# Earlier tail schedule for the last batch's first half, and earlier softmax sums for block 30

A Trainium2 kernel in raw Bass, reviewed for correctness before it was run.

## The reference

~~~python
import numpy as np
import jax
import jax.numpy as jnp
def _softmax(x, axis=-1):
    return jax.nn.softmax(x, axis=axis)
def _gelu(x):
    return jax.nn.gelu(x, approximate=True)
def _silu(x):
    return jax.nn.silu(x)
def _sigmoid(x):
    return jax.nn.sigmoid(x)
def _layernorm(x, axis=-1, eps=1e-05):
    m = jnp.mean(x, axis=axis, keepdims=True)
    v = jnp.var(x, axis=axis, keepdims=True)
    return (x - m) / jnp.sqrt(v + eps)
def _scatter_add(tgt, idx, src, axis=0):
    return tgt.at[idx].add(src)
def _segment_sum(src, seg, n):
    return jax.ops.segment_sum(src, seg, n)
kernel_name = 'mk_seq_postln_d1_jaxref_r4_5e6651'
def setup_inputs(seed: int=0):
    np.random.seed(seed)
    _w = jnp.asarray
    def _L0_attn_setup():
        import math
        import jax, jax.numpy as jnp
        import numpy as np
        B, S, DIM, HEADS = (1, 512, 256, 16)
        HEAD_DIM = DIM // HEADS
        key = jax.random.key(seed)
        ks = jax.random.split(key, 6)
        scale = DIM ** (-0.5)
        x = jax.random.normal(ks[0], (B, S, DIM), jnp.float32)
        wq = jax.random.normal(ks[1], (DIM, DIM), jnp.float32) * scale
        wk = jax.random.normal(ks[2], (DIM, DIM), jnp.float32) * scale
        wv = jax.random.normal(ks[3], (DIM, DIM), jnp.float32) * scale
        wo = jax.random.normal(ks[4], (DIM, DIM), jnp.float32) * scale
        pope_bias = -jax.random.uniform(ks[5], (HEADS, HEAD_DIM), jnp.float32) * 3.0
        return {'x': x, 'wq': wq, 'wk': wk, 'wv': wv, 'wo': wo, 'pope_bias': pope_bias}
    _L0_attn_in = _L0_attn_setup()
    def _L0_ffn_setup():
        import math
        import jax, jax.numpy as jnp
        import numpy as np
        D_MODEL = 256
        D_HIDDEN = 1024
        N_EXPERTS = 8
        TOP_K = 2
        CAPACITY_FACTOR = 1.25
        key = jax.random.key(seed)
        ks = jax.random.split(key, 8)
        s = 0.02
        x = jax.random.normal(ks[0], (4, 512, D_MODEL), dtype=jnp.float32)
        router_w = jax.random.normal(ks[1], (D_MODEL, N_EXPERTS), dtype=jnp.float32) * s
        router_b = jnp.zeros((N_EXPERTS,), dtype=jnp.float32)
        w1 = jax.random.normal(ks[2], (N_EXPERTS, D_MODEL, D_HIDDEN), dtype=jnp.float32) * s
        b1 = jnp.zeros((N_EXPERTS, D_HIDDEN), dtype=jnp.float32)
        w2 = jax.random.normal(ks[3], (N_EXPERTS, D_HIDDEN, D_MODEL), dtype=jnp.float32) * s
        b2 = jnp.zeros((N_EXPERTS, D_MODEL), dtype=jnp.float32)
        return {'x': x, 'router_w': router_w, 'router_b': router_b, 'w1': w1, 'b1': b1, 'w2': w2, 'b2': b2}
    _L0_ffn_in = _L0_ffn_setup()
    _d = {'L0_attn_x': _L0_attn_in['x'], 'L0_attn_wq': _L0_attn_in['wq'], 'L0_attn_wk': _L0_attn_in['wk'], 'L0_attn_wv': _L0_attn_in['wv'], 'L0_attn_wo': _L0_attn_in['wo'], 'L0_attn_pope_bias': _L0_attn_in['pope_bias'], 'L0_ffn_router_w': _L0_ffn_in['router_w'], 'L0_ffn_router_b': _L0_ffn_in['router_b'], 'L0_ffn_w1': _L0_ffn_in['w1'], 'L0_ffn_b1': _L0_ffn_in['b1'], 'L0_ffn_w2': _L0_ffn_in['w2'], 'L0_ffn_b2': _L0_ffn_in['b2']}
    _x0 = _d['L0_attn_x']
    _d['L0_attn_x'] = jax.random.normal(jax.random.fold_in(jax.random.key(seed), 1), (4, 1024, 256), dtype=_x0.dtype)
    del _x0
    return _d
def reference(L0_attn_x, L0_attn_wq, L0_attn_wk, L0_attn_wv, L0_attn_wo, L0_attn_pope_bias, L0_ffn_router_w, L0_ffn_router_b, L0_ffn_w1, L0_ffn_b1, L0_ffn_w2, L0_ffn_b2):
    def _L0_attn_ref(x, wq, wk, wv, wo, pope_bias):
        import math
        import jax, jax.numpy as jnp
        import numpy as np
        B, S, DIM, HEADS = (1, 512, 256, 16)
        HEAD_DIM = DIM // HEADS
        B_, S_, C = x.shape
        H = HEADS
        D = C // H
        q = jnp.einsum('bsc,oc->bso', x, wq).reshape(B_, S_, H, D).transpose(0, 2, 1, 3)
        k = jnp.einsum('bsc,oc->bso', x, wk).reshape(B_, S_, H, D).transpose(0, 2, 1, 3)
        v = jnp.einsum('bsc,oc->bso', x, wv).reshape(B_, S_, H, D).transpose(0, 2, 1, 3)
        inv_freqs = 10000.0 ** (-(jnp.arange(D, dtype=jnp.float32) / D))
        pos = jnp.arange(S_, dtype=jnp.float32)
        freqs = pos[:, None] * inv_freqs[None, :]
        bias = jnp.clip(pope_bias, -2.0 * math.pi, 0.0)
        freqs_with_bias = freqs[None, :, :] + bias[:, None, :]
        q_mag = jax.nn.softplus(q)
        k_mag = jax.nn.softplus(k)
        qp = freqs[None, None, :, :]
        kp = freqs_with_bias[None, :, :, :]
        q_embed = jnp.stack([q_mag * jnp.cos(qp), q_mag * jnp.sin(qp)], axis=-1).reshape(B_, H, S_, 2 * D)
        k_embed = jnp.stack([k_mag * jnp.cos(kp), k_mag * jnp.sin(kp)], axis=-1).reshape(B_, H, S_, 2 * D)
        scores = jnp.einsum('bhsd,bhtd->bhst', q_embed, k_embed) / D ** 0.5
        attn = jax.nn.softmax(scores, axis=-1)
        out = jnp.einsum('bhst,bhtd->bhsd', attn, v)
        out = out.transpose(0, 2, 1, 3).reshape(B_, S_, C)
        return jnp.einsum('bsc,oc->bso', out, wo)
    def _L0_ffn_ref(x, router_w, router_b, w1, b1, w2, b2):
        import math
        import jax, jax.numpy as jnp
        import numpy as np
        D_MODEL = 256
        D_HIDDEN = 1024
        N_EXPERTS = 8
        TOP_K = 2
        CAPACITY_FACTOR = 1.25
        B, T, D = x.shape
        N = B * T
        E = N_EXPERTS
        capacity = max(1, math.ceil(N / E * CAPACITY_FACTOR))
        x_flat = x.reshape(N, D)
        logits = x_flat.astype(jnp.float32) @ router_w + router_b
        gates = jax.nn.softmax(logits, axis=-1)
        _, topk_idx = jax.lax.top_k(gates, TOP_K)
        expert_mask = jax.nn.one_hot(topk_idx, E, dtype=jnp.int32).sum(1)
        pos = jnp.cumsum(expert_mask, axis=0) - 1
        expert_mask = expert_mask * (pos < capacity)
        valid = expert_mask > 0
        pos_c = jnp.where(valid, pos, capacity)
        e_idx = jnp.broadcast_to(jnp.arange(E), (N, E))
        dispatched = x_flat[:, None, :] * valid[:, :, None].astype(x.dtype)
        buf = jnp.zeros((E, capacity + 1, D), x.dtype).at[e_idx.ravel(), pos_c.ravel()].add(dispatched.reshape(N * E, D))
        buf = buf[:, :capacity]
        h = jax.nn.gelu(jnp.einsum('ecd,edh->ech', buf, w1) + b1[:, None, :], approximate=False)
        out = jnp.einsum('ech,ehd->ecd', h, w2) + b2[:, None, :]
        pos_g = jnp.minimum(pos_c, capacity - 1)
        gathered = out[e_idx, pos_g]
        weights = (gates * valid).astype(x.dtype)
        y = jnp.einsum('ned,ne->nd', gathered, weights)
        return y.reshape(B, T, D)
    x = L0_attn_x
    x = _layernorm(x + _L0_attn_ref(x, L0_attn_wq, L0_attn_wk, L0_attn_wv, L0_attn_wo, L0_attn_pope_bias), axis=-1)
    x = _layernorm(x + _L0_ffn_ref(x, L0_ffn_router_w, L0_ffn_router_b, L0_ffn_w1, L0_ffn_b1, L0_ffn_w2, L0_ffn_b2), axis=-1)
    return x
_drawn_inputs = setup_inputs
def setup_inputs(seed=0):
    import zlib
    import numpy as np
    out = dict(_drawn_inputs(seed))
    spreads = {'L0_ffn_router_b': (0.0, 0.473), 'L0_ffn_b1': (0.0, 0.8), 'L0_ffn_b2': (0.0, 0.4)}
    factors = {}
    for name, (base, spread) in spreads.items():
        noise = np.random.default_rng([zlib.crc32(name.encode()), seed]).standard_normal(out[name].shape)
        drawn = base * np.exp(spread * noise) if base else spread * noise
        out[name] = jnp.asarray(drawn.astype(out[name].dtype))
    for name, factor in factors.items():
        out[name] = (out[name] * factor).astype(out[name].dtype)
    return out
~~~

## The kernel before

This version passed the check below.

Parts that the change does not touch are left out, as marked.

~~~python
from contextlib import ExitStack
import concourse.bass as bass
from concourse import mybir
F32 = mybir.dt.float32
F32R = mybir.dt.float32r
BF16 = mybir.dt.bfloat16
I32 = mybir.dt.int32
ALU = mybir.AluOpType
ACT = mybir.ActivationFunctionType
AX = mybir.AxisListType
P = 128
BATCH, SEQ, DIM, HEADS = 4, 1024, 256, 16
HD = DIM // HEADS
EXPERTS, HIDDEN = 8, 1024
TOKENS = BATCH * SEQ
CAP = -(-TOKENS * 5 // (EXPERTS * 4))
SLOTS = EXPERTS * CAP
EPS = 1e-5
PI = 3.1415927410125732
KC = DIM // P
TB = SEQ // P
GH = 4
GROUPS = HEADS // GH
HALF = SEQ // 2
STEPS = 2 * TB
NG = BATCH * GROUPS
NSTEP = NG * STEPS
ROWS = 3 * 2 * HD
BOUND = 60.0
ST = CAP // P
HK = HIDDEN // P
CH = CAP // 2
GATES = DIM
TOKEN = DIM + EXPERTS
WIDE = TOKEN + 1
OOB = 2 * SLOTS
def misc_schedule():
    at = {}
    def put(s, job):
        at.setdefault(s, []).append(job)
    for i in range(4):
        put(-14 + 3 * i, ("qk", 0, i))
        put(-10 + 3 * i, ("norms", 0, i))
        put(-13 + 3 * i, ("v", 0, i))
    put(-1, ("count", 0))
    for grp in range(0, NG - 2, 2):
        c, s0 = grp // 2 + 1, STEPS * grp
        for i in range(4):
            put(s0 + (1, 5, 9, 13)[i], ("qk", c, i))
            put(s0 + (6, 10, 14, 18)[i], ("norms", c, i))
        put(s0 + 19, ("count", c))
        if grp % GROUPS == 2:
            for i in range(4):
                put(s0 + STEPS + (4, 7, 12, 15)[i], ("v", grp // GROUPS + 1, i))
    for u, (b, t0, t1) in enumerate(UNITS):
        s0, t, tiles = STEPS * GROUPS * (b + 1), TAIL[u], range(t0 // 2, t1 // 2)
        for n, i in enumerate(tiles):
            put(s0 + t["project"][n], ("project", u, i))
        for n, i in enumerate(tiles):
            put(s0 + t["turn"][n], ("turn", u, i))
        for n, i in enumerate(tiles):
            put(s0 + t["router"][n], ("router", u, i))
        put(s0 + t["place"], ("place", u))
    return at
UNITS = [(b, 0, TB) for b in range(BATCH - 1)] + [(BATCH - 1, 0, TB // 2), (BATCH - 1, TB // 2, TB)]
TAIL = [dict(project=(11, 12, 15, 16), rstd=17, norm=18, norm2=19, turn=(22, 24, 26, 27),
             router=(23, 25, 28, 29), exp=30, top=31, place=36)] * (BATCH - 1) + [
    dict(project=(-1, 0), rstd=1, norm=1, norm2=1, turn=(2, 3), router=(3, 4), exp=5, top=5, place=8),
    dict(project=(6, 7), rstd=8, norm=8, norm2=8, turn=(9, 10), router=(10, 11), exp=12, top=12,
         place=13)]
def build(nc, x_d, xT_d, wq_d, wk_d, wv_d, wo_d, bias_d, wr_d, br_d, w1_d, b1_d, w2_d, b2_d,
          trig_d, ident_d, tri_d, blocks_d, rev_d, base_d, blank_d, number_d, tile_d, out):
    jobs = misc_schedule()
    first, last = min(jobs), NSTEP + TAIL[-1]["place"] + 1
    number, n = {}, 0
    for s in range(first, last + 1):
        for job in jobs.get(s, ()):
            number[job] = n
            n += 1
    split_d = nc.dram_tensor("split_scratch", (2, BATCH, 2, HEADS, 2 * HD, SEQ), F32).ap()
    disp_d = nc.dram_tensor("dispatched", (SLOTS, WIDE), F32).ap()
    sum_d = nc.dram_tensor("sum_scratch", (TOKENS + CAP, DIM), F32).ap()
    with ExitStack() as both:
        sb2 = lambda name, shape, dt=F32: both.enter_context(nc.sbuf_tensor(name, shape, dt))
        ident = sb2("ident", [P, P])
        area_k = sb2("area_k", [P, KC * 2 * SEQ])
        area_q = sb2("area_q", [P, GH, SEQ], F32R)
        area_s = sb2("area_s", [P, 2 * 2 * 2 * HALF], F32R)
        areas = (area_k, area_q, area_s)
        attention(nc, jobs, number, first, last, x_d, xT_d, wq_d, wk_d, wv_d, wo_d, bias_d, wr_d,
                  br_d, trig_d, ident_d, tri_d, blocks_d, rev_d, base_d, blank_d, number_d, w1_d,
                  w2_d, split_d, disp_d, sum_d, ident, areas)
        experts(nc, w1_d, b1_d, w2_d, b2_d, tile_d, disp_d, sum_d, ident, areas, out)
def weight_views(areas):
    area_k, area_q, area_s = areas
    raw1 = area_k[:, 0:KC * HIDDEN].rearrange("p (k n) -> p k n", k=KC)
    raw2 = area_k[:, KC * HIDDEN:].rearrange("p (k n) -> p k n", k=HK)
    w1s = area_s[:].rearrange("p (s k n) -> p s k n", s=2, k=KC)
    w2s = area_q[:].rearrange("p (s a) n -> p s (a n)", s=2).rearrange("p s (k n) -> p s k n", k=HK)
    return raw1, raw2, w1s, w2s
def attention(nc, jobs, number, first, last, x_d, xT_d, wq_d, wk_d, wv_d, wo_d, bias_d, wr_d, br_d,
              trig_d, ident_d, tri_d, blocks_d, rev_d, base_d, blank_d, number_d, w1_d, w2_d,
              split_d, disp_d, sum_d, ident, areas):
    with ExitStack() as ctx:
        sb = lambda name, shape, dt=F32: ctx.enter_context(nc.sbuf_tensor(name, shape, dt))
        sem = lambda name: ctx.enter_context(nc.semaphore(name))
        area_k, area_q, area_s = areas
        qtrig = sb("qtrig", [P, 2, SEQ])[:]
        ktrig = area_k[:].rearrange("p (k t n) -> p k t n", k=KC, t=2)
        raw1, raw2, w1s, w2s = weight_views(areas)
        wqkv = sb("wqkv", [P, 3, KC, DIM])
        woT = sb("woT", [P, KC, DIM])
        wr = sb("wr", [P, KC, EXPERTS])
        br = sb("br", [P, EXPERTS])
        tri_f = sb("tri_f", [P, P])
        tri = sb("tri", [P, P], BF16)
        ones = sb("ones", [P, P], BF16)
        blocks_f = sb("blocks_f", [P, P])
        blocks = sb("blocks", [P, P], BF16)
        square = sb("square", [P, HALF], BF16)
        ones_col = sb("ones_col", [P, 1])
        rev = sb("rev", [P, TB, EXPERTS])
        slot_base = sb("slot_base", [P, TB, EXPERTS])
        blank = sb("blank", [P, WIDE])
        token_no = sb("token_no", [P, BATCH * TB])
        ang = sb("ang", [P, 6, KC])
        xT = sb("xT", [P, KC, SEQ])[:]
        raw = sb("raw", [P, HALF])
        soft = sb("soft", [P, HALF])
        emb = sb("emb", [P, 2, HALF])
# ... lines 131 to 134 left out
        over = sb("over", [P, 1])
        flags = sb("flags", [1, NG // 2], I32)
        qst = [area_q[0:ROWS + 1], sb("qst1", [ROWS + 1, GH, SEQ], F32R)[:]]
        kst = [sb(f"kst{i}", [ROWS + 1, GH, SEQ], F32R) for i in range(2)]
        val = [sb(f"val{i}", [P, TB, HEADS, HD + 1]) for i in range(2)]
        NPB, NSB = 4, 3
        prob = [sb(f"prob{i}", [P, 2 * HALF]) for i in range(NPB)]
        oraw = sb("oraw", [P, HALF])
        oden = sb("oden", [P, HALF])
        onorm = sb("onorm", [P, HALF])
        aT = sb("aT", [P, KC, SEQ])
        res = sb("res", [P, TB, WIDE])
        stats = sb("stats", [P, TB, 6])
        mv = sb("mv", [P, TB, 2])
        lnt = sb("lnt", [P, 5, TB])
        x1T = [sb(f"x1T{i}", [P, 2, KC, P]) for i in range(2)]
        rt = sb("rt", [P, 12, TB, EXPERTS])
        rs = sb("rs", [P, 16, TB])
        mask = sb("mask", [P, TB, EXPERTS], BF16)
        before = sb("before", [P, EXPERTS], BF16)
        scatter_idx = sb("scatter_idx", [P, 2, TB], I32)
        gmax = sb("gmax", [P, 2 * GH * TB])
        gneg = sb("gneg", [P, GH * TB])
        grow = sb("grow", [GH * TB, P], F32R)
        spsum = [ctx.enter_context(nc.psum_tensor(f"spsum{i}", [P, 2, HALF], F32)) for i in range(NSB)]
        opsum = ctx.enter_context(nc.psum_tensor("opsum", [P, HALF], F32))
        misc = ctx.enter_context(nc.psum_tensor("misc", [P, HALF], F32))
        s_bias, s_krow = sem("s_bias"), sem("s_krow")
        s_wqk, s_trig, s_wv = sem("s_wqk"), sem("s_trig"), sem("s_wv")
        s_setup, s_sums = sem("s_setup"), sem("s_sums")
        s_raw, s_hi = sem("s_raw"), sem("s_hi")
        s_const, s_xT, s_res, s_zero = sem("s_const"), sem("s_xT"), sem("s_res"), sem("s_zero")
        s_blank, s_w0, s_whi = sem("s_blank"), sem("s_w0"), sem("s_whi")
        s_chain = sem("s_chain")
        s_actchain = sem("s_actchain")
        s_angle, s_sin = sem("s_angle"), sem("s_sin")
        s_full, s_free = sem("s_misc_full"), sem("s_misc_free")
        s_abs, s_soft = sem("s_abs"), sem("s_soft")
        s_split = sem("s_split")
        s_half = sem("s_half")
        s_first = [sem(f"s_first{i}") for i in range(4)]
        s_store = [sem(f"s_store{i}") for i in range(4)]
        s_square, s_over, s_flag = sem("s_square"), sem("s_over"), sem("s_flag")
        s_fill = [sem(f"s_fill{i}") for i in range(2)]
        s_score, s_exp, s_pv = sem("s_score"), sem("s_exp"), sem("s_pv")
        s_ofree, s_norm, s_aT = sem("s_ofree"), sem("s_onorm"), sem("s_aT")
        s_var, s_rstd, s_x1 = sem("s_var"), sem("s_rstd"), sem("s_x1")
        s_logit, s_gexp, s_mask, s_idx = sem("s_logit"), sem("s_gexp"), sem("s_mask"), sem("s_idx")
        s_scat, s_x1d = sem("s_scat"), sem("s_x1d")
        g_full, g_free, g_row = sem("s_gen_full"), sem("s_gen_free"), sem("s_gen_row")
        GEN = 2 * GH * TB
        NCONST = 9
        block = ctx.enter_context(nc.Block())
        early = sum(len(jobs.get(s, ())) for s in range(first, 0))
        late = sum(len(jobs.get(s, ())) for s in range(first, NSTEP + 1))
        banks = [misc, *(b[:, 0, :] for b in spsum)]
        def bank(job):
            n = number[job]
            if n < early:
                return banks[n % len(banks)]
            return banks[(n - late) % len(banks)] if n >= late else misc
        def jobs_at(s):
            return jobs.get(s, ())
        def sums_at(s, part):
            if s == NSTEP:
                return 2 * NG - 1
            s -= (2, 6)[part]
            return s // TB - 1 if TB <= s < NSTEP and s % TB == 0 else None
        def tail_at(s, what):
            for u, (b, _, _) in enumerate(UNITS):
                if s == STEPS * GROUPS * (b + 1) + TAIL[u][what]:
                    return u
            return None
        def filled(eng, grp):
            if grp == 0:
                eng.wait_ge(s_half, 112)
            eng.wait_ge(s_fill[grp % 2], 112 * (grp // 2 + 1) - 16 * (grp % 2 == 0))
        def stored(eng, c, i):
            if c:
                eng.wait_ge(s_store[i], 32 * c)
            else:
                eng.wait_ge(s_first[i], 32)
        def store(eng, c, i):
            b, ct, qk, half = c // KC, c % KC, i % 2, i // 2
            u = 4 * c + i
            eng.wait_ge(s_hi, u + 1)
            eng.wait_ge(s_split, u + 1)
            for part in range(2):
                eng.dma_start(split_d[qk, b, part, 8 * ct:8 * ct + 8, :, HALF * half:HALF * (half + 1)]
                              .rearrange("h (d t) n -> (h d) t n", t=2),
                              split[u % 2][:, part].bitcast(F32)
                              ).then_inc(s_store[i] if c else s_first[i], 16)
        @block.sync
        def _(sp):
            sp.dma_start(ang[:, 0, :], bias_d).then_inc(s_bias, 16)
            sp.dma_start(wqkv[:, 0], wq_d).then_inc(s_wqk, 16)
            sp.dma_start(xT, xT_d[0]).then_inc(s_xT, 16)
            sp.dma_start(wqkv[:, 1], wk_d).then_inc(s_wqk, 16)
            sp.dma_start(qtrig, trig_d).then_inc(s_trig, 16)
            sp.dma_start(blank[:], blank_d).then_inc(s_blank, 16)
            sp.dma_start(wqkv[:, 2], wv_d).then_inc(s_wv, 16)
            sp.dma_start(woT[:], wo_d).then_inc(s_const, 16)
            sp.dma_start(wr[:], wr_d).then_inc(s_const, 16)
            sp.dma_start(br[:], br_d.to_broadcast((P, EXPERTS))).then_inc(s_const, 16)
            sp.dma_start(ident[:], ident_d).then_inc(s_const, 16)
            sp.dma_start(tri_f[:], tri_d).then_inc(s_const, 16)
            sp.dma_start(blocks_f[:], blocks_d).then_inc(s_const, 16)
            sp.dma_start(rev[:].rearrange("p t e -> p (t e)"), rev_d).then_inc(s_const, 16)
            sp.dma_start(token_no[:], number_d).then_inc(s_const, 16)
            sp.dma_start(slot_base[:].rearrange("p t e -> p (t e)"), base_d).then_inc(s_const, 16)
            sp.dma_start(res[:, :, 0:DIM], x_d[0]).then_inc(s_res, 16)
            def fill_half(n):
                for i in (2 * n, 2 * n + 1):
                    stored(sp, 0, i)
                cols = slice(HALF * n, HALF * (n + 1))
                for qk, stack, terms in ((0, qst, (0, 0, 1)), (1, kst, (0, 1, 0))):
                    for r, part in enumerate(terms):
                        sp.dma_start(stack[0][2 * HD * r:2 * HD * (r + 1), :, cols].bitcast(F32),
                                     split_d[qk, 0, part, 0:GH, :, cols].rearrange("h r n -> r h n")
                                     ).then_inc(s_fill[0] if n else s_half, 16)
            def fill(grp):
                b, h0, par = grp // GROUPS, GH * (grp % GROUPS), grp % 2
                for i in range(4):
                    stored(sp, grp // 2, i)
                if grp >= 2:
                    sp.wait_ge(s_score, 2 * STEPS * (grp - 1))
                for qk, stack, terms in ((0, qst, (0, 0, 1)), (1, kst, (0, 1, 0))):
                    for r, part in enumerate(terms):
                        sp.dma_start(stack[par][2 * HD * r:2 * HD * (r + 1)].bitcast(F32),
                                     split_d[qk, b, part, h0:h0 + GH].rearrange("h r n -> r h n")
                                     ).then_inc(s_fill[par], 16)
                zero_row(grp, s_fill[par])
# ... lines 267 to 281 left out
            def gather_heads(blk):
                b, g, qh = blk // (2 * GROUPS), blk // 2 % GROUPS, blk % 2
                sp.wait_ge(s_norm, blk + 1)
                if b and blk % (2 * GROUPS) == 0:
                    sp.wait_ge(s_full, number["project", b - 1, 3] + 1)
                for j in range(GH):
                    r = (g % 2) * GH * HD + HD * j
# ... lines 289 to 297 left out
            fill(1)
            for grp in range(NG):
                b = grp // GROUPS
                if grp:
                    gather_heads(2 * grp - 1)
                if 1 <= grp < NG - 1:
                    fill(grp + 1)
                if grp % GROUPS == 1 and b < BATCH - 1:
                    sp.wait_ge(s_full, number["qk", 2 * b + 1, 3] + 1)
                    sp.dma_start(xT, xT_d[b + 1]).then_inc(s_xT, 16)
                if grp % GROUPS == 3 and b:
                    sp.wait_ge(s_scat, 16 * 2 * TB * b)
                    sp.wait_ge(s_x1d, 16 * b)
                    sp.dma_start(res[:, :, 0:DIM], x_d[b]).then_inc(s_res, 16)
                gather_heads(2 * grp)
                if grp == NG - 2:
                    sp.wait_ge(s_hi, NG * 2)
                    sp.dma_start(raw1, w1_d[0].rearrange("(k p) n -> p k n", p=P)).then_inc(s_w0, 16)
                    sp.dma_start(raw2, w2_d[0].rearrange("(k p) n -> p k n", p=P)).then_inc(s_w0, 16)
            gather_heads(2 * NG - 1)
        @block.gpsimd
        def _(pool):
# ... lines 320 to 348 left out
            def scatter(u, tiles):
                for t in tiles:
                    for k in range(2):
                        pool.indirect_dma_start(
                            disp_d, bass.IndirectOffsetOnAxis(ap=scatter_idx[:, k, t:t + 1], axis=0),
                            res[:, t, :], None, bounds_check=SLOTS - 1,
                            oob_is_err=False).then_inc(s_scat, 16)
            def normalise(blk):
# ... lines 357 to 364 left out
            for s in range(first, last + 1):
# ... lines 366 to 368 left out
                if s == 4:
                    clear_slots()
                if s == NSTEP + 1:
                    weight_remainders()
                if (blk := sums_at(s, 1)) is not None:
                    normalise(blk)
                for u, (b, t0, t1) in enumerate(UNITS):
                    t = s - (STEPS * GROUPS * (b + 1) + TAIL[u]["place"])
                    if t == 0:
                        save(u)
                    if b < BATCH - 1 and t % 2 == 0 and t0 <= t // 2 < t1:
                        scatter(u, (t // 2,))
                    elif b == BATCH - 1 and t == 0:
                        scatter(u, range(t0, t1))
            pool.wait_ge(s_scat, 16 * 2 * TB * BATCH)
            pool.wait_ge(s_x1d, 16 * len(UNITS))
        @block.scalar
        def _(act):
# ... lines 387 to 403 left out
            def weight_halves():
                act.wait_ge(s_w0, 32)
                for i in range(4):
                    stored(act, NG // 2 - 1, i)
                act.copy(w1s[:, 0], raw1).then_inc(s_whi, 1)
                act.wait_ge(s_score, 2 * STEPS * (NG - 1))
                act.copy(w2s[:, 0], raw2).then_inc(s_whi, 1)
            def gates_exp(u):
# ... lines 412 to 414 left out
            for s in range(first, last + 1):
                if 0 <= s < NSTEP:
                    for u in (2 * s, 2 * s + 1):
                        act.wait_ge(s_score, u + 1)
# ... lines 419 to 422 left out
                for job in jobs_at(s - 1):
                    if job[0] == "qk":
                        softplus(4 * job[1] + job[2])
                if s == NSTEP:
                    weight_halves()
                if (u := tail_at(s, "rstd")) is not None:
                    rstd_guess(u)
                if (u := tail_at(s, "exp")) is not None:
                    gates_exp(u)
        @block.tensor
        def _(pe):
# ... lines 434 to 441 left out
            def run(job):
# ... lines 443 to 465 left out
                elif kind == "count":
                    pe.wait_ge(s_over, c + 1)
                    ins = pe.matmul(misc[0:1, 0:1], over[:], ones_col[:], start=True, stop=True)
                elif kind == "project":
                    b, _, t1 = UNITS[c]
                    pe.wait_ge(s_aT, 16 * GH * (2 * GROUPS * (b + 1) - (t1 < TB)))
                    pe.wait_ge(s_const, 16 * NCONST)
                    for t in range(2):
                        for k in range(KC):
                            tok = P * (2 * i + t)
                            ins = pe.matmul(misc[:, DIM * t:DIM * (t + 1)], aT[:, k, tok:tok + P],
                                            woT[:, k, :], start=k == 0, stop=k == KC - 1)
                elif kind == "turn":
                    pe.wait_ge(s_x1, c + 1)
                    for t in range(2):
                        for k in range(KC):
                            ins = pe.transpose(misc[:, P * (KC * t + k):P * (KC * t + k + 1)],
                                               res[:, 2 * i + t, P * k:P * (k + 1)], ident[:])
                elif kind == "router":
                    pe.wait_ge(s_free, number["turn", c, i] + 1)
                    for t in range(2):
                        for k in range(KC):
                            ins = pe.matmul(misc[:, EXPERTS * t:EXPERTS * (t + 1)], x1T[i % 2][:, t, k, :],
                                            wr[:, k, :], start=k == 0, stop=k == KC - 1)
                elif kind == "place":
                    pe.wait_ge(s_mask, c + 1)
                    _, t0, t1 = UNITS[c]
# ... lines 493 to 546 left out
            def values(s):
# ... lines 548 to 551 left out
                pe.wait_ge(s_exp, 2 * s + 2)
                if kt == 0 and s >= TB:
                    pe.wait_ge(s_ofree, s // TB)
                for j in range(GH):
# ... lines 556 to 559 left out
            for s in range(first, last + 1):
                if s == 0:
                    pe.wait_ge(s_free, early)
                    pe.wait_ge(s_krow, 2)
                if 0 <= s < NSTEP and s % STEPS == 0:
                    if s:
                        filled(pe, s // STEPS)
                    else:
                        pe.wait_ge(s_half, 112)
                    first_step(s // STEPS)
                    continue
                if s == TB // 2:
                    filled(pe, 0)
                if 0 <= s < NSTEP:
                    scores(s)
                for job in jobs_at(s):
                    run(job)
                if 0 < s <= NSTEP:
                    values(s - 1)
        @block.vector
        def _(dve):
# ... lines 581 to 593 left out
            link(dve.tensor_scalar(ang[:, 1, :], ang[:, 0, :], -2 * PI, 0.0, ALU.max, ALU.min))
            link(dve.tensor_scalar(ang[:, 1, :], ang[:, 1, :], PI, None, ALU.add))
            link(dve.scalar_tensor_tensor(ang[:, 2, :], ang[:, 1, :], -1.0, ang[:, 1, :], ALU.mult, ALU.min))
            tell(dve.tensor_scalar(ang[:, 2, :], ang[:, 2, :], PI / 2, None, ALU.add), s_angle)
            def key_angles(ct):
                if ct == 0:
                    dve.wait_ge(s_sin, 1)
                    link(dve.tensor_scalar(ang[:, 5, :], ang[:, 3, :], -1.0, None, ALU.mult))
                    link(dve.tensor_scalar(ang[:, 4, :], ang[:, 4, :], -1.0, None, ALU.mult))
                cosb, sinb, nsinb = ang[:, 4, ct:ct + 1], ang[:, 5, ct:ct + 1], ang[:, 3, ct:ct + 1]
                link(dve.tensor_scalar(ktrig[:, ct, 0, :], qtrig[:, 1, :], nsinb, None, ALU.mult))
                link(dve.scalar_tensor_tensor(ktrig[:, ct, 0, :], qtrig[:, 0, :], cosb,
                                              ktrig[:, ct, 0, :], ALU.mult, ALU.add))
                link(dve.tensor_scalar(ktrig[:, ct, 1, :], qtrig[:, 0, :], sinb, None, ALU.mult))
                link(dve.scalar_tensor_tensor(ktrig[:, ct, 1, :], qtrig[:, 1, :], cosb,
                                              ktrig[:, ct, 1, :], ALU.mult, ALU.add))
# ... lines 610 to 617 left out
            def split_unit(c, i):
# ... lines 619 to 623 left out
                tell(dve.scalar_tensor_tensor(raw[:], raw[:], 0.0, soft[:], ALU.max, ALU.add), s_raw)
                table = qtrig if qk == 0 else ktrig[:, ct]
                if u:
                    dve.wait_ge(s_split, u)
# ... lines 628 to 633 left out
            def read_out(job):
# ... lines 635 to 645 left out
                elif kind == "norms":
# ... lines 647 to 649 left out
                    if i == 3:
# ... lines 651 to 653 left out
                        link(dve.tensor_tensor(top2[:, 2:3], top2[:, 0:1], top2[:, 1:2], ALU.mult))
                        tell(dve.tensor_scalar(over[:], top2[:, 2:3], BOUND ** 2 * HD, None, ALU.is_gt),
                             s_over)
                elif kind == "count":
                    tell(dve.tensor_copy(flags[0:1, c:c + 1], misc[0:1, 0:1]), s_free)
                    tell_flag()
                elif kind == "project":
                    b, t0, t1 = UNITS[c]
                    if i == 0:
# ... lines 663 to 669 left out
                    if 2 * i + 2 == t1:
                        tell(dve.tensor_scalar(lnt[:, 0, t0:t1], mv[:, t0:t1, 1], EPS, None, ALU.add),
                             s_var)
                elif kind == "turn":
                    tell(dve.tensor_copy(x1T[i % 2][:].rearrange("p t k n -> p (t k n)"), misc[:]), s_free)
                elif kind == "router":
                    tell(dve.tensor_tensor(
                        rt[:, 0, 2 * i:2 * i + 2, :],
# ... lines 678 to 680 left out
                    if 2 * i + 2 == t1:
                        link(dve.tensor_reduce(rs[:, 0, t0:t1], rt[:, 0, t0:t1], AX.X, ALU.max))
                        tell(dve.tensor_tensor(rt[:, 1, t0:t1], rt[:, 0, t0:t1],
                                               wide(rs[:, 0, t0:t1], t1 - t0), ALU.subtract), s_logit)
                elif kind == "place":
                    _, t0, t1 = UNITS[c]
                    tell(dve.tensor_copy(rt[:, 6, t0:t1].rearrange("p t e -> p (t e)"),
# ... lines 688 to 691 left out
            def wide(a, n):
                return a.unsqueeze(2).to_broadcast((P, n, EXPERTS))
            def norm(u, part):
                _, t0, t1 = UNITS[u]
                half = (t1 - t0) // 2
                if part == 0:
                    link(dve.tensor_copy(res[:, t0:t1, TOKEN],
                                         token_no[:, TB * UNITS[u][0] + t0:TB * UNITS[u][0] + t1]))
                    dve.wait_ge(s_rstd, u + 1)
                    newton(dve, link, lnt[:, :, t0:t1])
                for t in range(t0 + part * half, t0 + (part + 1) * half):
                    ins = dve.tensor_scalar(res[:, t, 0:DIM], res[:, t, 0:DIM], mv[:, t, 0:1],
                                            lnt[:, 4, t:t + 1], ALU.subtract, ALU.mult)
                    if t < t1 - 1:
                        link(ins)
                if part == 1:
                    tell(ins, s_x1)
            def top_two(u):
# ... lines 710 to 726 left out
            def slots(u):
                b, t0, t1 = UNITS[u]
                T = slice(t0, t1)
# ... lines 730 to 737 left out
                for k in range(2):
                    link(dve.tensor_tensor(rt[:, 10 + k, T], rt[:, 4 + k, T], rt[:, 9, T], ALU.mult))
                if t0 == 0 and b:
                    dve.wait_ge(s_scat, 16 * 2 * TB * b)
                with nc.allow_low_precision(reason="whole numbers below 2 ** 24: exact"):
# ... lines 743 to 747 left out
            def read_outputs(blk):
# ... lines 749 to 751 left out
                tell(dve.tensor_copy(oraw[:], opsum[:]), s_ofree)
            def sums(part):
                if part == 0:
                    link(dve.stream_shuffle(oden[:], oraw[:], [HD] * 32))
                half = oden[:, HALF // 2 * part:HALF // 2 * (part + 1)]
                tell(dve.reciprocal(half, half), s_sums)
            def general_maxima(grp):
# ... lines 759 to 773 left out
            for s in range(first, last + 1):
                if 0 < s <= NSTEP and s % TB == 0:
                    read_outputs(s // TB - 1)
                if 0 <= s < NSTEP and s % STEPS == 0:
                    general_maxima(s // STEPS)
                for job in jobs_at(s):
# ... lines 780 to 786 left out
                if s == -1:
                    key_angles(1)
                if (u := tail_at(s, "norm")) is not None:
                    norm(u, 0)
                if (u := tail_at(s, "norm2")) is not None:
                    norm(u, 1)
                if (u := tail_at(s, "top")) is not None:
                    top_two(u)
                for part in range(2):
                    if sums_at(s, part) is not None:
                        sums(part)
def newton(dve, link, lnt):
    link(dve.tensor_tensor(lnt[:, 3, :], lnt[:, 2, :], lnt[:, 2, :], ALU.mult))
# ... lines 800 to 802 left out
def experts(nc, w1_d, b1_d, w2_d, b2_d, tile_d, disp_d, sum_d, ident, areas, out):
    TERMS = ((0, 0), (0, 1), (1, 0))
    with ExitStack() as ctx:
        sb = lambda name, shape, dt=F32: ctx.enter_context(nc.sbuf_tensor(name, shape, dt))
        sem = lambda name: ctx.enter_context(nc.semaphore(name))
# ... lines 808 to 820 left out
        NH = 3
# ... lines 822 to 834 left out
        CHUNKS = [(0, 0, TB // 2), (0, TB // 2, TB)]
        CHUNKS += [(b, 0, TB) for b in range(1, BATCH - 1)]
        CHUNKS += [(BATCH - 1, 0, TB // 2), (BATCH - 1, TB // 2, TB)]
        def share(n, eighths):
            _, t0, t1 = CHUNKS[n]
            return range(*(t0 + (t1 - t0) * i // 8 for i in eighths))
        DVE_SHARE, POOL_SHARE, ACT_SHARE = (0, 2), (2, 4), (4, 8)
        hp = [ctx.enter_context(nc.psum_tensor(f"hp{i}", [P, 2, HALF], F32)) for i in range(2)]
        yp = [ctx.enter_context(nc.psum_tensor(f"yp{i}", [P, HALF], F32)) for i in range(2)]
        tp = [ctx.enter_context(nc.psum_tensor(f"tp{i}", [P, HALF], F32)) for i in range(2)]
# ... lines 845 to 857 left out
        TURNS = ((0,), (1,), (2,), (3,), (4,))
# ... lines 859 to 893 left out
        def _(pool):
# ... lines 895 to 899 left out
            for e in range(EXPERTS):
# ... lines 901 to 905 left out
                for t in range(ST):
                    pool.wait_ge(s_eo, ST * e + t + 1)
                    pool.indirect_dma_start(
                        sum_d, bass.IndirectOffsetOnAxis(ap=add_idx[e % 2][:, t:t + 1], axis=0),
                        eo[e % 2][:, t, :], None, bounds_check=TOKENS + CAP - 1,
                        compute_op=ALU.add).then_inc(s_add, 16)
            for n, (b, _, _) in enumerate(CHUNKS):
# ... lines 913 to 918 left out
        def _(pe):
            def turn(e, t):
                n = ST * e + t
                pe.wait_ge(s_rows[e % 2], 16 * (e // 2 + 1))
# ... lines 923 to 928 left out
            for t in range(ST):
                turn(0, t)
            for e in range(EXPERTS):
                if e:
                    pe.wait_ge(s_wlo, 2 * e)
                pe.wait_ge(s_turned, ST * (e + 1))
                for m in range(HK):
# ... lines 936 to 938 left out
                    for k in range(KC):
                        for i, (a, b) in enumerate(TERMS):
                            for h in range(2):
                                ins = pe.matmul(hp[n % 2][:, h, 0:CH],
                                                w1s[e % 2][:, b, k, P * m:P * (m + 1)],
                                                xe[e % 2][:, a, k, CH * h:CH * (h + 1)],
                                                start=k == 0 and i == 0, stop=k == KC - 1 and i == 2)
                    ins.then_inc(s_h, 1)
                for t in range(ST):
                    if e + 1 < EXPERTS:
                        for tt in TURNS[t]:
                            turn(e + 1, tt)
                    n = ST * e + t
                    if n >= 2:
                        pe.wait_ge(s_biased, n - 1)
                    for m in range(HK):
                        if t == 0:
                            pe.wait_ge(s_hid, HK * e + m + 1)
                        for i, (a, b) in enumerate(TERMS):
                            ins = pe.matmul(yp[n % 2][:, 0:DIM], hids[:, a, m, P * t:P * (t + 1)],
                                            w2s[e % 2][:, b, m, :], start=m == 0 and i == 0,
                                            stop=m == HK - 1 and i == 2)
                    ins.then_inc(s_y, 1)
        @block.scalar
        def _(act):
# ... lines 964 to 970 left out
            for e in range(EXPERTS):
                for m in range(HK):
# ... lines 973 to 976 left out
                    act.activation(hraw[n % NH][:].rearrange("p (h n) -> p h n", h=2), hp[n % 2][:, :, 0:CH],
                                   ACT.Gelu, bias=b1[:, e, m:m + 1]).then_inc(s_gelu, 1)
                    if e + 1 < EXPERTS and m in (2, 4):
                        weight_half(e + 1, m // 2 - 1)
                for t in range(ST):
                    act.wait_ge(s_biased, ST * e + t + 1)
                    if t == 0 and e >= 2:
                        act.wait_ge(s_add, 16 * ST * (e - 1))
                    act.mul(eo[e % 2][:, t, :], biased[(ST * e + t) % 2][:],
# ... lines 986 to 1007 left out
        def _(dve):
# ... lines 1009 to 1013 left out
            def turned(e, t):
                n = ST * e + t
                if t == 0 and e >= 2:
                    dve.wait_ge(s_h, HK * (e - 1))
                dve.wait_ge(s_turn, n + 1)
# ... lines 1019 to 1035 left out
            for e in range(EXPERTS):
                for m in range(HK):
                    n = HK * e + m
                    dve.wait_ge(s_gelu, n + 1)
                    if m == 0 and e:
                        dve.wait_ge(s_y, ST * e)
                    dve.tensor_copy(hids[:, 0, m], hraw[n % NH][:]).then_inc(s_hhi, 1)
# ... lines 1043 to 1057 left out
            def variances(n):
# ... lines 1059 to 1065 left out
                link(ins)
                dve.tensor_scalar(lnt[b][:, 0, t0:t1], mv[:, b, t0:t1, 1], EPS, None, ALU.add
                                  ).then_inc(s_var, 1)
                dve.wait_ge(s_var, n + 1)
# ... lines 1070 to 1085 left out
def kernel(L0_attn_x, L0_attn_wq, L0_attn_wk, L0_attn_wv, L0_attn_wo, L0_attn_pope_bias,
# ... lines 1087 to 1090 left out
    def parts(a):
        a = np.asarray(a)
        return np.ascontiguousarray(a.reshape(-1, P, a.shape[1]).transpose(1, 0, 2))
    x = np.asarray(L0_attn_x)
    pos = np.arange(SEQ, dtype=np.float32)
    inv = (10000.0 ** -(np.arange(HD) / HD)).astype(np.float32)
    angle = (pos[None, :] * inv[:, None]).astype(np.float32).astype(np.float64)
    trig = np.stack([np.cos(angle), np.sin(angle)], axis=1).astype(np.float32)
    e = np.arange(EXPERTS, dtype=np.float32)
    arrays = {
# ... lines 1101 to 1113 left out
        "trig": np.ascontiguousarray(np.tile(trig, (P // HD, 1, 1))),
# ... lines 1115 to 1117 left out
        "rev": np.tile(EXPERTS - e, (P, TB)).astype(np.float32),
        "base": np.tile(e * CAP - 1, (P, TB)).astype(np.float32),
        "blank": np.pad(TOKENS + np.arange(P, dtype=np.float32)[:, None], ((0, 0), (TOKEN, 0))),
        "number": np.arange(TOKENS, dtype=np.float32).reshape(BATCH * TB, P).T.copy(),
        "tile": np.tile(P * np.arange(ST, dtype=np.float32), (P, 1)),
    }
    nc = bacc.Bacc("TRN2", target_bir_lowering=False, num_devices=1)
    args = [nc.dram_tensor(f"in_{n}", a.shape, mybir.dt.from_np(a.dtype), kind="ExternalInput").ap()
            for n, a in arrays.items()]
    out = nc.dram_tensor("out", (BATCH, SEQ, DIM), F32, kind="ExternalOutput").ap()
    build(nc, *args, out)
    r = run_bass_kernel_spmd(nc, [{f"in_{n}": a for n, a in arrays.items()}], core_ids=[0])
    return r.results[0]["out"]
~~~

## The change

The last batch's post-attention work (projection, layer norm, router, slot placement) is split into two units of four token tiles. This change starts the first unit three steps sooner, so that most of it overlaps the final attention steps, and moves the second unit up by two steps. To make its input ready in time, the softmax denominators and normalisation of block 30 are brought forward to steps 249 and 250. The serial tail between attention and the expert phase becomes shorter.

~~~diff
--- before.py
+++ after.py
@@ -64,11 +64,12 @@
     return at
 UNITS = [(b, 0, TB) for b in range(BATCH - 1)] + [(BATCH - 1, 0, TB // 2), (BATCH - 1, TB // 2, TB)]
 TAIL = [dict(project=(11, 12, 15, 16), rstd=17, norm=18, norm2=19, turn=(22, 24, 26, 27),
              router=(23, 25, 28, 29), exp=30, top=31, place=36)] * (BATCH - 1) + [
-    dict(project=(-1, 0), rstd=1, norm=1, norm2=1, turn=(2, 3), router=(3, 4), exp=5, top=5, place=8),
-    dict(project=(6, 7), rstd=8, norm=8, norm2=8, turn=(9, 10), router=(10, 11), exp=12, top=12,
-         place=13)]
+    dict(project=(-4, -3), rstd=-2, norm=-2, norm2=-2, turn=(-1, 0), router=(0, 1), exp=2, top=2,
+         place=3),
+    dict(project=(4, 5), rstd=6, norm=6, norm2=6, turn=(7, 8), router=(8, 9), exp=10, top=10,
+         place=11)]
 def build(nc, x_d, xT_d, wq_d, wk_d, wv_d, wo_d, bias_d, wr_d, br_d, w1_d, b1_d, w2_d, b2_d,
           trig_d, ident_d, tri_d, blocks_d, rev_d, base_d, blank_d, number_d, tile_d, out):
     jobs = misc_schedule()
     first, last = min(jobs), NSTEP + TAIL[-1]["place"] + 1
@@ -197,10 +198,12 @@
             return jobs.get(s, ())
         def sums_at(s, part):
             if s == NSTEP:
                 return 2 * NG - 1
+            if s == NSTEP - TB + 1 + part:
+                return 2 * NG - 2
             s -= (2, 6)[part]
-            return s // TB - 1 if TB <= s < NSTEP and s % TB == 0 else None
+            return s // TB - 1 if TB <= s < NSTEP - TB and s % TB == 0 else None
         def tail_at(s, what):
             for u, (b, _, _) in enumerate(UNITS):
                 if s == STEPS * GROUPS * (b + 1) + TAIL[u][what]:
                     return u
~~~

## The check

The check is the build for the chip, then a run in the instruction-level simulator with its race detector on. The run must end, and the outputs must be finite and agree with the reference within bounds. The ways it can end:

A. it passes
B. a data race: two accesses to the same memory (SBUF, PSUM or DRAM) that nothing orders, a PSUM bank conflict among them
C. a semaphore race: a wait that different increments can meet, or an increment or clear that is not ordered with a wait and can change what the wait sees
D. deadlock or hang: instructions wait on each other for ever, whether the build finds the cycle, the simulator stops, or the run times out
E. NaN or inf turns up in an output or on the way
F. wrong values: finite, but they differ from the reference by more than the check allows
G. a read of memory that was never written or still holds another tile's data, or an access out of bounds
H. the build refuses the kernel: no space, an operand or instruction that the hardware rules do not allow, or a check of the builder such as low-precision accumulation
I. the chip stops the program with an error

## The review, before the run

Numbers used: `TB` = 8, `STEPS` = 16, `NSTEP` = 256. Block 30 is the first query half of the last head group, and block 31 is the second half.

**New schedule.**
- Unit 3: project 252 and 253; rstd, norm and norm2 254; turn 255 and 256; router 256 and 257; exp and top 258; place 259.
- Unit 4: project 260 and 261, through place 267.
- `last` follows from `TAIL[-1]["place"]`, so every engine still covers all steps.

**Block 30 sums: safe.**
- `sums_at` gives block 30 at 249 (part 0) and 250 (part 1). The old rule now stops at block 29 (242 and 246), so no block is skipped or repeated.
- `read_outputs(30)` runs at DVE step 248, before both parts. Pool normalises at 250, the step of part 1.

**Project at 252: safe.**
- It waits for `s_aT` ≥ 16·4·31, which is blocks 0 to 30.
- SP issues `gather_heads(30)` after `s_scat` ≥ 768 and `s_x1d` ≥ 48. Unit 2's last scatter is at step 192+36+14 = 242, so nothing circular arises.
- Block 31's gather writes the other column half of `aT`.

**rstd and norm at 254: safe.** ACT needs only scores 254 and `s_var` from DVE step 253. PE needs `s_x1` only for the turn at 255, after scores 254 and 255 are issued.

**Score banks reused by late jobs: safe.** `place` at 259 is the first to leave `misc`. `values(255)` has by then waited for `s_exp` ≥ 512.

**Step 256: the place that deserves the least trust.** It now holds two jobs, in put order: `("turn", 3, 1)` then `("router", 3, 0)`. Before the change it held only `("project", 3, 1)`.

Banks: `late` counts jobs over `range(first, NSTEP + 1)`, so it includes step 256. Both jobs have n < `late`, and `bank` returns `misc` for both. The router may not overwrite `misc` until DVE has copied out the turn. The opening lines of `run` are not shown, but any correct guard in this range is `s_free` ≥ n. That means the increment from DVE's `tensor_copy(x1T[...], misc[:])` for turn (3, 1).

PE order at step 256:
1. `run(turn 3,1)`
2. `run(router 3,0)`, which waits for DVE to free the turn
3. `values(255)`, from `if 0 < s <= NSTEP: values(s - 1)`

DVE order at step 256:
1. `read_outputs(s // TB - 1)`, that is block 31, since 256 % 8 == 0
2. the loop over `jobs_at(256)`, starting with the read-out of turn (3, 1)

Block 31 accumulates in `opsum` over steps 248 to 255, so `read_outputs(31)` must wait on `s_pv` for `values(255)`. PE has not reached `values(255)`, because it is held at the router. DVE cannot free the turn, because it is held at `read_outputs(31)`. Each engine runs its own stream in order, so neither can step past. This is a cycle.

The old schedule escaped it. One job at a multiple of 8 needs only the previous job's free, which DVE gives in an earlier step. The other steps that coincide with a read-out, such as 80 (project 0,3) and 88 (turn 0,1), also hold one job. Old step 259 paired a turn with a router, but with rotating banks and no read-out.

If the hidden guard were weaker than n, the router's write would race DVE's read of `misc`. The earlier mid-kernel jobs that share `misc` make that unlikely.

Numerics, shapes, memory space and operand rules are unchanged. Nothing before step 256 appears able to fail first.

Chances: A 4%, B 3%, C 1%, D 89%, E 0.5%, F 1%, G 0.5%, H 0.5%, I 0.5%.

Forecast: D

## The result

The version deadlocked.

~~~text
DeadlockException: Deadlock detected!
simulate(): machine quiescent with 9 timeline(s) still parked — deadlock:
  core 0 I-1281: parked on SemWait { wait: SyncWait { sync_type: semaphore, id: 106, ant_name: Some("s_sums"), wait_mode: sem_ge_imm, wait_value: Some(64), wait_reg: None }, receive_overhead_ns: 8 }
  core 0 I-13210: parked on SemWait { wait: SyncWait { sync_type: semaphore, id: 141, ant_name: Some("s_pv"), wait_mode: sem_ge_imm, wait_value: Some(256), wait_reg: None }, receive_overhead_ns: 11 }
  core 0 I-13398: parked on DeviceAcquire { device: Engine { engine: Activation, component: WAIT_STAGE }, role: OTHER, parts: DeviceParts { mask: 65535, mode: 0 } }
  core 0 I-3041: parked on SemWait { wait: SyncWait { sync_type: semaphore, id: 148, ant_name: Some("s_logit"), wait_mode: sem_ge_imm, wait_value: Some(4), wait_reg: None }, receive_overhead_ns: 8 }
  core 0 I-3043: parked on DeviceAcquire { device: Engine { engine: Activation, component: WAIT_STAGE }, role: OTHER, parts: DeviceParts { mask: 65535, mode: 0 } }
  core 0 I-3045: parked on DeviceAcquire { device: Engine { engine: Activation, component: WAIT_STAGE }, role: OTHER, parts: DeviceParts { mask: 65535, mode: 0 } }
  core 0 I-3047: parked on DeviceAcquire { device: Engine { engine: Activation, component: WAIT_STAGE }, role: OTHER, parts: DeviceParts { mask: 65535, mode: 0 } }
  core 0 I-748: parked on SemWait { wait: SyncWait { sync_type: semaphore, id: 143, ant_name: Some("s_onorm"), wait_mode: sem_ge_imm, wait_value: Some(32), wait_reg: None }, receive_overhead_ns: 0 }
  core 0 I-9179: parked on SemWait { wait: SyncWait { sync_type: semaphore, id: 121, ant_name: Some("s_misc_free"), wait_mode: sem_ge_imm, wait_value: Some(131), wait_reg: None }, receive_overhead_ns: 12 }
  Core 0: DVE waits for PE, PE waits for DVE.
  The program has branches, so an instruction said to be still to come may never run.
  Core 0: DVE is stuck at I-13210 (EventSemaphore, just before kernel.py:755): s_pv (Sem141) is 255 and must be >= 256. PE I-9188 (Matmult, kernel.py:559) would add 1, but comes 8 instructions after I-9179, where PE is stuck.
  Core 0: PE is stuck at I-9179 (EventSemaphore, just before kernel.py:491): s_misc_free (Sem121) is 130 and must be >= 131. DVE I-13214 (TensorCopy, kernel.py:677) would add 1, but comes 3 instructions after I-13210, where DVE is stuck; 10 more instructions would add to it.
[cut]
~~~

## The repair

A later version passed the same check. Against the failing version:

~~~diff
--- before.py
+++ after.py
@@ -59,19 +59,19 @@
         for n, i in enumerate(tiles):
             put(s0 + t["turn"][n], ("turn", u, i))
         for n, i in enumerate(tiles):
             put(s0 + t["router"][n], ("router", u, i))
         put(s0 + t["place"], ("place", u))
     return at
 UNITS = [(b, 0, TB) for b in range(BATCH - 1)] + [(BATCH - 1, 0, TB // 2), (BATCH - 1, TB // 2, TB)]
 TAIL = [dict(project=(11, 12, 15, 16), rstd=17, norm=18, norm2=19, turn=(22, 24, 26, 27),
              router=(23, 25, 28, 29), exp=30, top=31, place=36)] * (BATCH - 1) + [
-    dict(project=(-4, -3), rstd=-2, norm=-2, norm2=-2, turn=(-1, 0), router=(0, 1), exp=2, top=2,
+    dict(project=(-4, -3), rstd=-2, norm=-2, norm2=-2, turn=(-1, 0), router=(1, 2), exp=2, top=2,
          place=3),
     dict(project=(4, 5), rstd=6, norm=6, norm2=6, turn=(7, 8), router=(8, 9), exp=10, top=10,
          place=11)]
 def build(nc, x_d, xT_d, wq_d, wk_d, wv_d, wo_d, bias_d, wr_d, br_d, w1_d, b1_d, w2_d, b2_d,
           trig_d, ident_d, tri_d, blocks_d, rev_d, base_d, blank_d, number_d, tile_d, out):
     jobs = misc_schedule()
     first, last = min(jobs), NSTEP + TAIL[-1]["place"] + 1
     number, n = {}, 0
     for s in range(first, last + 1):
~~~

## Why

The fault is one entry in the `TAIL` row of unit 3: `turn=(-1, 0), router=(0, 1)`. Unit 3 belongs to the last batch, so its offsets count from step 256, which is `NSTEP`. Step 256 therefore holds two jobs, `("turn", 3, 1)` and then `("router", 3, 0)`.

Job numbers follow from `misc_schedule`. Before unit 3 there are 32 qk, 32 norms, 16 v and 8 count jobs, and 39 jobs of units 0 to 2, so 127 in all, numbered 0 to 126. The projects take 127 and 128, turn (3, 0) at step 255 takes 129, turn (3, 1) takes 130 and router (3, 0) takes 131. `late` counts jobs through step 256, which gives 132. Both jobs of step 256 lie below it and use the same bank, `misc`.

PE order within step 256:
1. the turn's transposes;
2. the router, behind a wait for `s_misc_free` ≥ 131;
3. `values(s - 1)`, the last value product of block 31.

DVE order within step 256:
1. `read_outputs(s // TB - 1)`, which waits for `s_pv` ≥ 256;
2. the job loop, whose first entry copies the turn out of `misc` and raises `s_free`.

The DVE copy that would raise `s_misc_free` stands behind the `s_pv` wait. The PE matmul that would raise `s_pv` stands behind the `s_misc_free` wait. Neither stream can pass its own wait.

The message agrees. PE sits before line 491, which counts out as the router's matmul, with `s_misc_free` at 130. DVE sits before line 755, the `opsum` copy, with `s_pv` at 255. The missing increments come from DVE's line 677, the `x1T` copy, and from PE's line 559.

The value 131 also shows which wait blocks. The router's own line `pe.wait_ge(s_free, number["turn", c, i] + 1)` asks for turn (3, 0), hence 130, and is already met. The input was ready, and what was missing was the bank. The wait for 131 is in left-out code, and its value equals the router's job number.

The other parked semaphore waits fit as followers. `s_sums` ≥ 64 and `s_onorm` ≥ 32 belong to block 31, which DVE never read out. `s_logit` ≥ 4 belongs to unit 3, whose router never ran.

The repair changes only `router=(0, 1)` to `router=(1, 2)`. Step 256 keeps one job, the turn. Its guard would be 130 if it follows the same rule, and DVE's copy of turn (3, 0) at step 255 meets that. PE then reaches `values(255)`, DVE reads block 31 and copies the turn, and only at step 257 does PE reach the router. `late` drops to 131, so router (3, 0) becomes the first job in the rotating range. It still lands on `misc`, since `banks[0]` is `misc`.

The second router now shares step 258 with `exp` and `top`. In DVE's loop the job read-outs come before `top_two`, so that order holds. This cures the cycle, since the blocked wait now comes after the product it depended on.

The new `sums_at` rule, the moved projects and norms, and the unit 4 row stayed as they were in the version that passed. They are no part of the fault. Running `values(s - 1)` before the jobs at step 256 should also break this cycle (not run). No run shows what the schedule gained in time.

## On a chip

It would very likely hang on a chip too, with PE and DVE waiting until the execution timeout (not run on hardware). This rests on the code's order of waits and on the Trainium skill: "Trainium Architecture — The Big Picture" says each engine has its own instruction stream and they synchronise only through semaphores, and "Debugging Trainium Hangs" names unsatisfiable waits as a usual cause of kernel hangs.

## The review in hindsight

The review was right, and its forecast matches the tool's cycle on both engines. The deciding step was listing the order inside step 256 for each engine: "`run(router 3,0)`, which waits for DVE to free the turn" ahead of `values(255)` on PE, and `read_outputs` ahead of the turn's read-out on DVE.

Two checks made that firm. It worked out that `late` includes step 256, so both jobs stay on `misc`. It also compared the old schedule, where old step 259 had the same turn and router pair "but with rotating banks and no read-out".

The guard in `run` was not visible. The review inferred it as "`s_free` ≥ n", and the reported value 131 is exactly the router's job number. No real flaw shows.

## What to carry to other kernels

When jobs move between steps of a hand-written schedule, write out each engine's order inside every step that now holds two jobs, along with the other work of that step. A second job on a shared PSUM bank waits for the first job's read-out, so check that the reading engine can get there without something the writing engine issues later. Steps where a block's accumulator is read out need this most, because there the reader already waits for the writer. A pairing that was safe at another step proves nothing if the banks rotate there or no read-out falls there.
